# Edge pass: how the GpSimd queue holds its semaphore waits ahead of the indirect gather and scatter-add

A Trainium2 kernel in raw Bass, reviewed for correctness before it was run.

## The reference

~~~python
import numpy as np
import jax
import jax.numpy as jnp
def _softmax(x, axis=-1):
    return jax.nn.softmax(x, axis=axis)
def _gelu(x):
    return jax.nn.gelu(x, approximate=True)
def _silu(x):
    return jax.nn.silu(x)
def _sigmoid(x):
    return jax.nn.sigmoid(x)
def _layernorm(x, axis=-1, eps=1e-05):
    m = jnp.mean(x, axis=axis, keepdims=True)
    v = jnp.var(x, axis=axis, keepdims=True)
    return (x - m) / jnp.sqrt(v + eps)
def _scatter_add(tgt, idx, src, axis=0):
    return tgt.at[idx].add(src)
def _segment_sum(src, seg, n):
    return jax.ops.segment_sum(src, seg, n)
kernel_name = 'mk_gnn_resnorm_d2_gnn_r64_374269'
def setup_inputs(seed: int=0):
    np.random.seed(seed)
    _w = jnp.asarray
    def _rec_inputs():
        import jax
        import jax.numpy as jnp
        _gk = jax.random.key(seed)
        x = -0.0003713 + 1 * jax.random.normal(jax.random.fold_in(_gk, 1), (100000, 128), jnp.float32)
        src = jax.random.randint(jax.random.fold_in(_gk, 2), (50000,), 0, 100000, jnp.int32)
        dst = jax.random.randint(jax.random.fold_in(_gk, 3), (50000,), 0, 100000, jnp.int32)
        _o = jnp.argsort(dst, stable=True)
        src = src[_o]
        dst = dst[_o]
        return (x, src, dst)
    x, src, dst = _rec_inputs()
    def _L0_gnn_setup():
        import jax, jax.numpy as jnp
        import numpy as np
        N_NODES = 100000
        def _sage_conv(x, src, dst, Wl, bl, Wr):
            msg_sum = jax.ops.segment_sum(x[src], dst, num_segments=N_NODES)
            deg = jax.ops.segment_sum(jnp.ones_like(src, dtype=x.dtype), dst, num_segments=N_NODES)
            mean = msg_sum / jnp.maximum(deg, 1.0)[:, None]
            return mean @ Wl.T + bl + x @ Wr.T
        key = jax.random.key(seed)
        ks = jax.random.split(key, 8)
        in_ch, hid, E = (128, 128, 25000)
        x = jax.random.normal(ks[0], (N_NODES, in_ch), dtype=jnp.float32)
        edge_index = jax.random.randint(ks[1], (2, E), 0, N_NODES, dtype=jnp.int64)
        s1 = 1.0 / np.sqrt(in_ch)
        s2 = 1.0 / np.sqrt(hid)
        W1l = jax.random.uniform(ks[2], (hid, in_ch), jnp.float32, -s1, s1)
        b1l = jax.random.uniform(ks[3], (hid,), jnp.float32, -s1, s1)
        W1r = jax.random.uniform(ks[4], (hid, in_ch), jnp.float32, -s1, s1)
        W2l = jax.random.uniform(ks[5], (hid, hid), jnp.float32, -s2, s2)
        b2l = jax.random.uniform(ks[6], (hid,), jnp.float32, -s2, s2)
        W2r = jax.random.uniform(ks[7], (hid, hid), jnp.float32, -s2, s2)
        return {'x': x, 'edge_index': edge_index, 'W1l': W1l, 'b1l': b1l, 'W1r': W1r, 'W2l': W2l, 'b2l': b2l, 'W2r': W2r}
    _L0_gnn_all = _L0_gnn_setup()
    _L0_gnn_in = {k: v for k, v in _L0_gnn_all.items() if k in ('W1l', 'b1l', 'W1r', 'W2l', 'b2l', 'W2r')}
    del _L0_gnn_all
    def _L1_gnn_setup():
        import jax, jax.numpy as jnp
        import numpy as np
        N_NODES = 50000
        N_EDGES = 12500
        D_IN = 128
        HIDDEN = 256
        OUT = HIDDEN // 2
        def _glorot(key, shape):
            fan_in, fan_out = shape
            lim = jnp.sqrt(6.0 / (fan_in + fan_out))
            return jax.random.uniform(key, shape, jnp.float32, -lim, lim)
        def _sage_conv(x, src, dst, Wl, b, Wr):
            n = x.shape[0]
            agg = jax.ops.segment_sum(x[src], dst, num_segments=n)
            cnt = jax.ops.segment_sum(jnp.ones((src.shape[0],), x.dtype), dst, num_segments=n)
            mean = agg / jnp.maximum(cnt, 1.0)[:, None]
            return mean @ Wl + b + x @ Wr
        key = jax.random.key(seed)
        ks = jax.random.split(key, 11)
        x = jax.random.normal(ks[0], (N_NODES, D_IN), jnp.float32)
        edge_index = jax.random.randint(ks[1], (2, N_EDGES), 0, N_NODES, jnp.int64)
        return {'x': x, 'edge_index': edge_index, 'W1l': _glorot(ks[2], (D_IN, HIDDEN)), 'b1': jnp.zeros((HIDDEN,), jnp.float32), 'W1r': _glorot(ks[3], (D_IN, HIDDEN)), 'W2l': _glorot(ks[4], (HIDDEN, HIDDEN)), 'b2': jnp.zeros((HIDDEN,), jnp.float32), 'W2r': _glorot(ks[5], (HIDDEN, HIDDEN)), 'W3l': _glorot(ks[6], (HIDDEN, OUT)), 'b3': jnp.zeros((OUT,), jnp.float32), 'W3r': _glorot(ks[7], (HIDDEN, OUT))}
    _L1_gnn_all = _L1_gnn_setup()
    _L1_gnn_in = {k: v for k, v in _L1_gnn_all.items() if k in ('W1l', 'b1', 'W1r', 'W2l', 'b2', 'W2r', 'W3l', 'b3', 'W3r')}
    del _L1_gnn_all
    return {'x': x, 'src': src, 'dst': dst, 'L0_gnn_W1l': _L0_gnn_in['W1l'], 'L0_gnn_b1l': _L0_gnn_in['b1l'], 'L0_gnn_W1r': _L0_gnn_in['W1r'], 'L0_gnn_W2l': _L0_gnn_in['W2l'], 'L0_gnn_b2l': _L0_gnn_in['b2l'], 'L0_gnn_W2r': _L0_gnn_in['W2r'], 'L1_gnn_W1l': _L1_gnn_in['W1l'], 'L1_gnn_b1': _L1_gnn_in['b1'], 'L1_gnn_W1r': _L1_gnn_in['W1r'], 'L1_gnn_W2l': _L1_gnn_in['W2l'], 'L1_gnn_b2': _L1_gnn_in['b2'], 'L1_gnn_W2r': _L1_gnn_in['W2r'], 'L1_gnn_W3l': _L1_gnn_in['W3l'], 'L1_gnn_b3': _L1_gnn_in['b3'], 'L1_gnn_W3r': _L1_gnn_in['W3r']}
def reference(x, src, dst, L0_gnn_W1l, L0_gnn_b1l, L0_gnn_W1r, L0_gnn_W2l, L0_gnn_b2l, L0_gnn_W2r, L1_gnn_W1l, L1_gnn_b1, L1_gnn_W1r, L1_gnn_W2l, L1_gnn_b2, L1_gnn_W2r, L1_gnn_W3l, L1_gnn_b3, L1_gnn_W3r):
    import jax
    import jax.numpy as jnp
    def _L0_gnn_ref(x, edge_index, W1l, b1l, W1r, W2l, b2l, W2r):
        import jax, jax.numpy as jnp
        import numpy as np
        N_NODES = 100000
        def _sage_conv(x, src, dst, Wl, bl, Wr):
            msg_sum = jax.ops.segment_sum(x[src], dst, num_segments=N_NODES)
            deg = jax.ops.segment_sum(jnp.ones_like(src, dtype=x.dtype), dst, num_segments=N_NODES)
            mean = msg_sum / jnp.maximum(deg, 1.0)[:, None]
            return mean @ Wl.T + bl + x @ Wr.T
        src, dst = (edge_index[0], edge_index[1])
        h = _sage_conv(x, src, dst, W1l, b1l, W1r)
        h = jax.nn.relu(h)
        h = _sage_conv(h, src, dst, W2l, b2l, W2r)
        return h
    def _L1_gnn_ref(x, edge_index, W1l, b1, W1r, W2l, b2, W2r, W3l, b3, W3r):
        import jax, jax.numpy as jnp
        import numpy as np
        N_NODES = 50000
        N_EDGES = 12500
        D_IN = 128
        HIDDEN = 256
        OUT = HIDDEN // 2
        def _glorot(key, shape):
            fan_in, fan_out = shape
            lim = jnp.sqrt(6.0 / (fan_in + fan_out))
            return jax.random.uniform(key, shape, jnp.float32, -lim, lim)
        def _sage_conv(x, src, dst, Wl, b, Wr):
            n = x.shape[0]
            agg = jax.ops.segment_sum(x[src], dst, num_segments=n)
            cnt = jax.ops.segment_sum(jnp.ones((src.shape[0],), x.dtype), dst, num_segments=n)
            mean = agg / jnp.maximum(cnt, 1.0)[:, None]
            return mean @ Wl + b + x @ Wr
        src, dst = (edge_index[0], edge_index[1])
        h = jax.nn.relu(_sage_conv(x, src, dst, W1l, b1, W1r))
        h = jax.nn.relu(_sage_conv(h, src, dst, W2l, b2, W2r))
        h = _sage_conv(h, src, dst, W3l, b3, W3r)
        return h
    edge_index = jnp.stack([src, dst])
    x = _layernorm(x + _L0_gnn_ref(x, edge_index, L0_gnn_W1l, L0_gnn_b1l, L0_gnn_W1r, L0_gnn_W2l, L0_gnn_b2l, L0_gnn_W2r), axis=-1)
    x = _layernorm(x + _L1_gnn_ref(x, edge_index, L1_gnn_W1l, L1_gnn_b1, L1_gnn_W1r, L1_gnn_W2l, L1_gnn_b2, L1_gnn_W2r, L1_gnn_W3l, L1_gnn_b3, L1_gnn_W3r), axis=-1)
    return x
_drawn_inputs = setup_inputs
def setup_inputs(seed=0):
    import zlib
    import numpy as np
    out = dict(_drawn_inputs(seed))
    spreads = {'L1_gnn_b1': (0.0, 0.1), 'L1_gnn_b2': (0.0, 0.1), 'L1_gnn_b3': (0.0, 0.1)}
    factors = {'L0_gnn_b1l': 2.905}
    for name, (base, spread) in spreads.items():
        noise = np.random.default_rng([zlib.crc32(name.encode()), seed]).standard_normal(out[name].shape)
        drawn = base * np.exp(spread * noise) if base else spread * noise
        out[name] = jnp.asarray(drawn.astype(out[name].dtype))
    for name, factor in factors.items():
        out[name] = (out[name] * factor).astype(out[name].dtype)
    return out
~~~

## The kernel before

This version passed the check below.

~~~python
from contextlib import ExitStack
import concourse.bass as bass
from concourse import mybir
ALU = mybir.AluOpType
ACT = mybir.ActivationFunctionType
F32 = mybir.dt.float32
F32R = mybir.dt.float32r
I32 = mybir.dt.int32
P = 128
T = 4
GROUP = P * T
EPS = 1e-5
NOWHERE = 1 << 30
class Signal:
    def __init__(self, sem, step=1):
        self.sem, self.step, self.base = sem, step, 0
    def at(self, k):
        return k * self.step + self.base
    def passed(self, k):
        self.base += k * self.step
class Program:
    def __init__(self, nc, ctx, n_nodes, n_edges):
        self.nc, self.ctx, self.N, self.E = nc, ctx, n_nodes, n_edges
        self.groups = -(-n_nodes // GROUP)
        self.etiles = -(-n_edges // P)
        self.names = {}
        self.stage = "all"
    def signal(self, name, step=1):
        if name not in self.names:
            self.names[name] = Signal(self.ctx.enter_context(self.nc.semaphore(name)), step)
        return self.names[name]
    def sb(self, ctx, name, shape, dt=F32):
        return ctx.enter_context(self.nc.sbuf_tensor(f"{name}_{self.stage}", shape, dt))
    def ps(self, ctx, name, shape=(P, 512), dt=F32):
        return ctx.enter_context(self.nc.psum_tensor(f"{name}_{self.stage}", list(shape), dt))
def constants(pr):
    nc = pr.nc
    c = pr.ctx
    pr.ident = pr.sb(c, "ident", [P, P])
    pr.ones = pr.sb(c, "ones", [1, P])
    s_zero, s_ident, s_ones = pr.signal("ident_zeroed"), pr.signal("ident_ready"), pr.signal("ones_ready")
    with nc.Block() as block:
        @block.gpsimd
        def _(pool):
            pool.memset(pr.ident[:, :], 0.0).then_inc(s_zero.sem, 1)
            pool.memset(pr.ones[:, :], 1.0).then_inc(s_ones.sem, 1)
            pool.wait_ge(s_zero.sem, 1)
            pool.affine_select(out=pr.ident[:, :], in_=pr.ident[:, :], compare_op=ALU.not_equal, fill=1.0,
                               base=0, pattern=[[-1, P]], channel_multiplier=1).then_inc(s_ident.sem, 1)
            pool.wait_ge(s_ident.sem, 1)
            pool.wait_ge(s_ones.sem, 1)
def edge_tables(pr, src, dst):
    nc, E = pr.nc, pr.E
    J = pr.etiles
    C = -(-E // P)
    C += -C % 8
    full = E // C
    rest = E - full * C
    rows_full, rest_q = E // P, E % P
    pr.t_src = pr.sb(pr.ctx, "t_src", [P, J], I32)
    pr.t_out = pr.sb(pr.ctx, "t_out", [P, J], I32)
    pr.t_dst = pr.sb(pr.ctx, "t_dst", [P, J])
    pr.t_rec = pr.sb(pr.ctx, "t_rec", [P, J])
    rec_dram = nc.dram_tensor("rec_scratch", [P * C], F32, kind="Internal").ap()
    src1, dst1 = src, dst
    RB = -(-J // P)
    rec_view = rec_dram
    with ExitStack() as c:
        d_here = pr.sb(c, "d_here", [P, C], I32)
        d_prev = pr.sb(c, "d_prev", [P, C], I32)
        d_next = pr.sb(c, "d_next", [P, C], I32)
        pos = pr.sb(c, "pos", [P, C])
        flag = pr.sb(c, "flag", [P, C])
        first = pr.sb(c, "first", [P, C])
        last = pr.sb(c, "last", [P, C])
        key = pr.sb(c, "key", [P, C])
        rows = pr.sb(c, "rows", [1, 4 * P])
        carry = pr.sb(c, "carry", [P, 2])
        r_src = pr.sb(c, "r_src", [P, RB, P], I32)
        r_dst = pr.sb(c, "r_dst", [P, RB, P], I32)
        r_srcf = pr.sb(c, "r_srcf", [P, RB, P])
        r_dstf = pr.sb(c, "r_dstf", [P, RB, P])
        r_rec = pr.sb(c, "r_rec", [P, RB, P])
        r_end = pr.sb(c, "r_end", [P, RB, P])
        r_out = pr.sb(c, "r_out", [P, RB, P])
        pt = [pr.ps(c, f"pt{i}") for i in range(4)]
        pc = pr.ps(c, "pc")
        s_fill, s_load, s_pos = pr.signal("tab_filled"), pr.signal("tab_loaded", 16), pr.signal("tab_pos")
        s_v, s_pe, s_rec = pr.signal("tab_dve"), pr.signal("tab_pe"), pr.signal("tab_rec", 16)
        block = c.enter_context(nc.Block())
        @block.gpsimd
        def _(pool):
            pool.iota(pos[:, :], pattern=[[1, C]], base=0, channel_multiplier=C,
                      allow_small_or_imprecise_dtypes=True).then_inc(s_pos.sem, 1)
        n_loads = []
        @block.sync
        def _(sp):
            sp.wait_ge(s_fill.sem, 5)
            def load(to, frm):
                sp.dma_start(to, frm).then_inc(s_load.sem, 16)
                n_loads.append(1)
            def scan_layout(tile, shift):
                lo = 1 if shift < 0 else 0
                if shift < 0:
                    load(tile[0:1, 1:C], dst1[0:C - 1].rearrange("(a n) -> a n", a=1))
                a, b = lo, full
                load(tile[a:b, :], dst1[a * C + shift:b * C + shift].rearrange("(p n) -> p n", n=C))
                left = rest - max(shift, 0)
                load(tile[full:full + 1, 0:left],
                     dst1[full * C + shift:full * C + shift + left].rearrange("(a n) -> a n", a=1))
            for tile, shift in ((d_here, 0), (d_prev, -1), (d_next, 1)):
                scan_layout(tile, shift)
            for tile, arr in ((r_src, src1), (r_dst, dst1)):
                for b in range(RB):
                    n = min(P, rows_full - b * P)
                    load(tile[0:n, b, :], arr[b * P * P:(b * P + n) * P].rearrange("(p n) -> p n", n=P))
                b, p = rows_full // P, rows_full % P
                load(tile[p:p + 1, b, 0:rest_q], arr[rows_full * P:E].rearrange("(a n) -> a n", a=1))
            sp.wait_ge(s_v.sem, K_REC)
            sp.dma_start(rec_view.rearrange("(p n) -> p n", n=C), key[:, :]).then_inc(s_rec.sem, 16)
            sp.wait_ge(s_rec.sem, 16)
            for b in range(RB):
                n = min(P, J - b * P)
                sp.dma_start(r_rec[0:n, b, :],
                             rec_view[b * P * P:(b * P + n) * P].rearrange("(p n) -> p n", n=P)
                             ).then_inc(s_rec.sem, 16)
        N_LOADS = len(n_loads)
        @block.vector
        def _(v):
            def step(ins, k):
                ins.then_inc(s_v.sem, 1)
                v.wait_ge(s_v.sem, k)
            for tile in (d_here, d_prev, d_next):
                v.memset(tile[:, :], -1).then_inc(s_fill.sem, 1)
            for tile in (r_src, r_dst):
                v.memset(tile[:, :, :], 0).then_inc(s_fill.sem, 1)
            v.wait_ge(s_load.sem, 16 * N_LOADS)
            v.wait_ge(s_pos.sem, 1)
            step(v.tensor_tensor(flag[:, :], d_here[:, :], d_prev[:, :], ALU.not_equal), 1)
            step(v.tensor_tensor(key[:, :], flag[:, :], pos[:, :], ALU.mult), 2)
            step(v.tensor_tensor_scan(first[:, :], key[:, :], key[:, :], 0.0, ALU.max, ALU.max), 3)
            step(v.tensor_tensor(flag[:, :], d_here[:, :], d_next[:, :], ALU.is_equal), 4)
            step(v.scalar_tensor_tensor(out=key[:, :], in0=flag[:, :], scalar=float(1 << 20),
                                        in1=pos[:, :], op0=ALU.mult, op1=ALU.add), 5)
            step(v.tensor_tensor_scan(last[:, ::-1], key[:, ::-1], key[:, ::-1], float(1 << 22),
                                      ALU.min, ALU.min), 6)
            v.wait_ge(s_pe.sem, 2)
            step(v.tensor_copy(rows[:, 0:2 * P], pc[0:1, 0:2 * P]), 7)
            step(v.tensor_tensor_scan(rows[:, 2 * P:3 * P], rows[:, 0:P], rows[:, 0:P], 0.0,
                                      ALU.max, ALU.max), 8)
            step(v.tensor_tensor_scan(rows[:, 4 * P - 1:3 * P - 1:-1], rows[:, 2 * P - 1:P - 1:-1],
                                      rows[:, 2 * P - 1:P - 1:-1], float(1 << 22), ALU.min, ALU.min), 9)
            step(v.memset(rows[:, 0:2 * P], 0.0), 10)
            step(v.tensor_copy(rows[:, 1:P], rows[:, 2 * P:3 * P - 1]), 11)
            step(v.tensor_scalar(rows[:, P:2 * P], rows[:, P:2 * P], float(1 << 22), None, ALU.add), 12)
            step(v.tensor_copy(rows[:, P:2 * P - 1], rows[:, 3 * P + 1:4 * P]), 13)
            v.wait_ge(s_pe.sem, 4)
            step(v.tensor_copy(carry[:, :], pc[:, 2 * P:2 * P + 2]), 14)
            step(v.tensor_scalar(first[:, :], first[:, :], carry[:, 0:1], None, ALU.max), 15)
            step(v.tensor_scalar(last[:, :], last[:, :], carry[:, 1:2], None, ALU.min), 16)
            step(v.scalar_tensor_tensor(out=flag[:, :], in0=last[:, :], scalar=1.0, in1=first[:, :],
                                        op0=ALU.add, op1=ALU.subtract), 17)
            step(v.tensor_scalar(flag[:, :], flag[:, :], 1.0, None, ALU.max), 18)
            step(v.reciprocal(key[:, :], flag[:, :]), K_REC)
            step(v.tensor_copy(r_srcf[:, :, :], r_src[:, :, :]), 20)
            step(v.tensor_copy(r_dstf[:, :, :], r_dst[:, :, :]), 21)
            step(v.memset(r_end[:, :, :], 0.0), 22)
            step(v.tensor_tensor(r_end[:, :, 0:P - 1], r_dst[:, :, 0:P - 1], r_dst[:, :, 1:P],
                                 ALU.is_equal), 23)
            step(v.scalar_tensor_tensor(out=r_out[:, :, :], in0=r_end[:, :, :], scalar=float(NOWHERE),
                                        in1=r_dstf[:, :, :], op0=ALU.mult, op1=ALU.add), 24)
            v.wait_ge(s_rec.sem, 16 * (1 + RB))
            v.wait_ge(s_pe.sem, 5)
            for n, (table, bank) in enumerate(((pr.t_src, 0), (pr.t_dst, 1), (pr.t_rec, 2), (pr.t_out, 3))):
                step(v.tensor_copy(table[:, :], pt[bank][:, 0:J]), 25 + n)
            v.memset(flag[:, 0:1], 0.0).then_inc(pr.signal("tables_ready").sem, 1)
        @block.tensor
        def _(pe):
            pe.wait_ge(s_v.sem, 6)
            pe.matmul(pc[0:1, 0:P], first[:, C - 1:C], pr.ident[:, :], start=True, stop=True).then_inc(s_pe.sem, 1)
            pe.matmul(pc[0:1, P:2 * P], last[:, 0:1], pr.ident[:, :], start=True, stop=True).then_inc(s_pe.sem, 1)
            pe.wait_ge(s_v.sem, 13)
            for n in range(2):
                pe.matmul(pc[:, 2 * P + n:2 * P + n + 1], rows[:, n * P:(n + 1) * P], pr.ones[:, 0:1],
                          start=True, stop=True).then_inc(s_pe.sem, 1)
            pe.wait_ge(s_v.sem, 24)
            pe.wait_ge(s_rec.sem, 16 * (1 + RB))
            for bank, tile in enumerate((r_srcf, r_dstf, r_rec, r_out)):
                for b in range(RB):
                    n = min(P, J - b * P)
                    mm = pe.transpose(pt[bank][:, b * P:b * P + n], tile[0:n, b, :], pr.ident[0:n, 0:n])
            mm.then_inc(s_pe.sem, 1)
K_REC = 19
def weights(pr, convs):
    nc = pr.nc
    for cv in convs:
        n = cv["name"]
        kt, fo = cv["w"], cv["f_out"]
        cv["l32"] = pr.sb(pr.ctx, f"{n}_l32", [P, kt, fo])
        cv["r_hi"] = pr.sb(pr.ctx, f"{n}_r_hi", [P, kt, fo], F32R)
        cv["r_lo"] = pr.sb(pr.ctx, f"{n}_r_lo", [P, kt, fo], F32R)
        cv["bias"] = pr.sb(pr.ctx, f"{n}_bias", [P, fo])
    with ExitStack() as c:
        raw = pr.sb(c, "w_raw", [P, 2, 512])
        brow = pr.sb(c, "b_row", [1, 256])
        r32 = pr.sb(c, "w_r32", [P, 512])
        pw = [pr.ps(c, f"pw{i}") for i in range(2)]
        pbias = pr.ps(c, "pbias")
        s_in, s_pe, s_out, s_mid = (pr.signal("w_loaded", 16), pr.signal("w_turned"), pr.signal("w_done"),
                                    pr.signal("w_mid"))
        block = c.enter_context(nc.Block())
        @block.sync
        def _(sp):
            for i, cv in enumerate(convs):
                if i:
                    sp.wait_ge(s_out.sem, i)
                kt, fo = cv["w"], cv["f_out"]
                for m, key in enumerate(("Wl", "Wr")):
                    to = raw[:, m, 0:kt * fo].rearrange("p (k n) -> p k n", k=kt)
                    if cv["turned"]:
                        sp.dma_start(raw[:, m, 0:P], cv[key]).then_inc(s_in.sem, 16)
                    else:
                        sp.dma_start(to, cv[key].rearrange("(k p) n -> p k n", p=P)).then_inc(s_in.sem, 16)
                sp.dma_start(brow[:, 0:fo], cv["b"].rearrange("(a n) -> a n", a=1)).then_inc(s_in.sem, 16)
        @block.tensor
        def _(pe):
            for i, cv in enumerate(convs):
                pe.wait_ge(s_in.sem, 48 * (i + 1))
                if i:
                    pe.wait_ge(s_out.sem, i)
                if cv["turned"]:
                    for m in range(2):
                        pe.transpose(pw[m][:, 0:P], raw[:, m, 0:P], pr.ident[:, :])
                pe.matmul(pbias[:, 0:cv["f_out"]], pr.ones[:, :], brow[:, 0:cv["f_out"]], start=True,
                          stop=True).then_inc(s_pe.sem, 1)
        @block.vector
        def _(v):
            for i, cv in enumerate(convs):
                n = cv["w"] * cv["f_out"]
                v.wait_ge(s_pe.sem, i + 1)
                v.wait_ge(s_in.sem, 48 * (i + 1))
                left, right = (pw[0][:, 0:n], pw[1][:, 0:n]) if cv["turned"] else (raw[:, 0, 0:n], raw[:, 1, 0:n])
                flat = lambda t: t[:, :, :].rearrange("p k n -> p (k n)")
                v.tensor_copy(flat(cv["l32"]), left)
                v.tensor_copy(cv["bias"][:, :], pbias[:, 0:cv["f_out"]])
                v.tensor_copy(r32[:, 0:n], right)
                v.tensor_copy(flat(cv["r_hi"]), right).then_inc(s_mid.sem, 1)
                v.wait_ge(s_mid.sem, i + 1)
                v.tensor_tensor(flat(cv["r_lo"]), r32[:, 0:n], flat(cv["r_hi"]).bitcast(F32),
                                ALU.subtract).then_inc(s_out.sem, 1)
def node_base(pr, g):
    return pr.N - GROUP if isinstance(g, int) and g == pr.groups - 1 else g * GROUP
def looped(eng, pr, body, ahead=0):
    G = pr.groups
    body(0)
    body(1)
    with eng.Fori(2, G - 2, 2) as g:
        body(g)
        body(g + 1, 1)
    body(G - 2)
    body(G - 1)
def dense_pass(pr, cv):
    nc, G = pr.nc, pr.groups
    kt, fo = cv["w"], cv["f_out"]
    U = fo // P
    per = T // U
    h, out, res, relu = cv["h"], cv["out"], cv.get("res"), cv["relu"]
    with ExitStack() as c:
        rows_in = pr.sb(c, "rows_in", [P, 2, T, kt * P])
        res_in = pr.sb(c, "res_in", [P, 2, T, fo]) if res is not None else None
        t_hi = pr.sb(c, "t_hi", [P, 2, kt, GROUP], F32R)
        t_lo = pr.sb(c, "t_lo", [P, 2, kt, GROUP], F32R)
        rows_out = pr.sb(c, "rows_out", [P, 2, T, fo])
        turned = [pr.ps(c, f"turned{i}") for i in range(2)]
        product = [pr.ps(c, f"product{i}") for i in range(4)]
        s_in = [pr.signal(f"rows_in{i}", 16) for i in range(2)]
        s_res = [pr.signal(f"res_in{i}", 16) for i in range(2)]
        s_t, s_hi, s_lo = pr.signal("turned_ready"), pr.signal("hi_ready"), pr.signal("lo_ready")
        s_mm, s_sum, s_out = pr.signal("product_ready"), pr.signal("biased"), pr.signal("rows_ready")
        s_st = [pr.signal(f"stored{i}", 16) for i in range(2)]
        block = c.enter_context(nc.Block())
        def each(eng, body):
            body(0, 0, True)
            body(1, 1, True)
            with eng.Fori(1, G // 2 - 1) as i:
                body(i * 2, 0, False)
                body(i * 2 + 1, 1, False)
            body(G - 2, 0, False)
            body(G - 1, 1, False)
        def view(t, g, width):
            n0 = node_base(pr, g)
            return t[bass.ds(n0, GROUP), 0:width].rearrange("(t p) f -> p t f", p=P)
        def half(g):
            return g // 2 if isinstance(g, int) else g // 2
        @block.sync
        def _(sp):
            def load(g, s, first):
                if not first:
                    sp.wait_ge(s_t.sem, s_t.at((g - 1) * kt))
                sp.dma_start(rows_in[:, s, :, :], view(h, g, kt * P)).then_inc(s_in[s].sem, 16)
                if res is not None:
                    if not first:
                        sp.wait_ge(s_out.sem, s_out.at((g - 1) * U))
                    sp.dma_start(res_in[:, s, :, :], view(res, g, fo)).then_inc(s_res[s].sem, 16)
            def store(g, s):
                sp.wait_ge(s_out.sem, s_out.at((g + 1) * U))
                if isinstance(g, int) and g == G - 1:
                    sp.wait_ge(s_st[1 - s].sem, s_st[1 - s].at(G // 2))
                sp.dma_start(view(out, g, fo), rows_out[:, s, :, :]).then_inc(s_st[s].sem, 16)
            load(0, 0, True)
            load(1, 1, True)
            with sp.Fori(0, G // 2 - 2) as i:
                for s in range(2):
                    store(i * 2 + s, s)
                    load(i * 2 + s + 2, s, False)
            for g in range(G - 4, G - 2):
                store(g, g % 2)
                load(g + 2, g % 2, False)
            store(G - 2, 0)
            store(G - 1, 1)
            for s in range(2):
                sp.wait_ge(s_st[s].sem, s_st[s].at(G // 2))
        def count2(g):
            return g // 2
        @block.tensor
        def _(pe):
            def transposes(g, i, s):
                pe.wait_ge(s_in[s].sem, s_in[s].at(i + 1))
                for k in range(kt):
                    n = g * kt + k
                    bank = (s * kt + k) % 2
                    if not (isinstance(g, int) and n < 2):
                        pe.wait_ge(s_lo.sem, s_lo.at(n - 1))
                    for t in range(T):
                        mm = pe.transpose(turned[bank][:, t * P:(t + 1) * P],
                                          rows_in[:, s, t, k * P:(k + 1) * P], pr.ident[:, :])
                    mm.then_inc(s_t.sem, 1)
            def products(g, i, s):
                pe.wait_ge(s_lo.sem, s_lo.at((g + 1) * kt))
                for u in range(U):
                    n = g * U + u
                    bank = product[(s * U + u) % 4]
                    if not (isinstance(g, int) and g * U + u < 2 * U):
                        pe.wait_ge(s_out.sem, s_out.at(n - 2 * U + 1))
                    for tt in range(per):
                        t = u * per + tt
                        to = bank[:, tt * fo:(tt + 1) * fo]
                        cols = slice(t * P, (t + 1) * P)
                        for k in range(kt):
                            pe.matmul(to, t_hi[:, s, k, cols], cv["r_hi"][:, k, :], start=(k == 0), stop=False)
                            pe.matmul(to, t_hi[:, s, k, cols], cv["r_lo"][:, k, :], start=False, stop=False)
                            mm = pe.matmul(to, t_lo[:, s, k, cols], cv["r_hi"][:, k, :], start=False,
                                           stop=(k == kt - 1))
                    mm.then_inc(s_mm.sem, 1)
            transposes(0, 0, 0)
            def both(g, i, s, more):
                if more:
                    transposes(g + 1, i + s, 1 - s)
                products(g, i, s)
            both(0, 0, 0, True)
            both(1, 0, 1, True)
            with pe.Fori(1, G // 2 - 1) as i:
                both(i * 2, i, 0, True)
                both(i * 2 + 1, i, 1, True)
            both(G - 2, G // 2 - 1, 0, True)
            both(G - 1, G // 2 - 1, 1, False)
        @block.scalar
        def _(act):
            def body(g, s, first):
                for k in range(kt):
                    n = g * kt + k
                    act.wait_ge(s_t.sem, s_t.at(n + 1))
                    if not first and k == 0:
                        act.wait_ge(s_mm.sem, s_mm.at((g - 1) * U))
                    act.activation(t_hi[:, s, k, :], turned[(s * kt + k) % 2][:, :],
                                   ACT.Relu if relu else ACT.Copy).then_inc(s_hi.sem, 1)
            each(act, body)
        @block.vector
        def _(v):
            def halves(g, s):
                for k in range(kt):
                    n = g * kt + k
                    v.wait_ge(s_hi.sem, s_hi.at(n + 1))
                    v.scalar_tensor_tensor(out=t_lo[:, s, k, :], in0=turned[(s * kt + k) % 2][:, :],
                                           scalar=0.0, in1=t_hi[:, s, k, :].bitcast(F32),
                                           op0=ALU.max if relu else ALU.add,
                                           op1=ALU.subtract).then_inc(s_lo.sem, 1)
            def sums(g, i, s, first):
                for u in range(U):
                    n = g * U + u
                    v.wait_ge(s_mm.sem, s_mm.at(n + 1))
                    if u == 0 and not first:
                        v.wait_ge(s_st[s].sem, s_st[s].at(i))
                    to = rows_out[:, s, u * per:(u + 1) * per, :]
                    frm = product[(s * U + u) % 4][:, :].rearrange("p (t f) -> p t f", f=fo)
                    bias = cv["bias"][:, :].unsqueeze(1).to_broadcast([P, per, fo])
                    if res is None:
                        v.tensor_tensor(to, frm, bias, ALU.add).then_inc(s_out.sem, 1)
                    else:
                        v.tensor_tensor(to, frm, bias, ALU.add).then_inc(s_sum.sem, 1)
                        v.wait_ge(s_sum.sem, s_sum.at(n + 1))
                        v.wait_ge(s_res[s].sem, s_res[s].at(i + 1))
                        v.tensor_tensor(to, to, res_in[:, s, u * per:(u + 1) * per, :],
                                        ALU.add).then_inc(s_out.sem, 1)
            halves(0, 0)
            halves(1, 1)
            sums(0, 0, 0, True)
            halves(2, 0)
            sums(1, 0, 1, True)
            with v.Fori(1, G // 2 - 1) as i:
                halves(i * 2 + 1, 1)
                sums(i * 2, i, 0, False)
                halves(i * 2 + 2, 0)
                sums(i * 2 + 1, i, 1, False)
            halves(G - 1, 1)
            sums(G - 2, G // 2 - 1, 0, False)
            sums(G - 1, G // 2 - 1, 1, False)
    for s in range(2):
        s_in[s].passed(G // 2)
        s_st[s].passed(G // 2)
        if res is not None:
            s_res[s].passed(G // 2)
    for q in (s_t, s_hi, s_lo):
        q.passed(G * kt)
    for q in (s_mm, s_out) + ((s_sum,) if res is not None else ()):
        q.passed(G * U)
def edge_pass(pr, cv):
    nc, J = pr.nc, pr.etiles
    kt, fo = cv["w"], cv["f_out"]
    h, out, relu = cv["h"], cv["out"], cv["relu"]
    with ExitStack() as c:
        i_src = pr.sb(c, "i_src", [P, 1], I32)
        i_out = pr.sb(c, "i_out", [P, 1], I32)
        dcol = pr.sb(c, "dcol", [P, 1])
        rcol = pr.sb(c, "rcol", [P, 1])
        rows = pr.sb(c, "e_rows", [P, kt * P])
        scaled = pr.sb(c, "e_scaled", [P, kt * P])
        same = pr.sb(c, "e_same", [P, P])
        sums = pr.sb(c, "e_sums", [P, kt, P])
        proj = pr.sb(c, "e_proj", [P, fo])
        p_dst = pr.ps(c, "p_dst")
        p_sum = pr.ps(c, "p_sum")
        p_out = pr.ps(c, "p_out")
        s_idx, s_got, s_add = pr.signal("e_idx"), pr.signal("e_gathered", 16), pr.signal("e_added", 16)
        s_v, s_pe, tables = pr.signal("e_dve"), pr.signal("e_pe"), pr.signal("tables_ready")
        block = c.enter_context(nc.Block())
        @block.gpsimd
        def _(pool):
            turn = pool.alloc_register(f"turn_{pr.stage}")
            bound = pool.to_reg(pr.N - 1)
            with pool.Fori(0, J) as j:
                pool.wait_ge(s_idx.sem, s_idx.at(j + 1))
                pool.reg_mov(turn, j)
                pool.indirect_dma_start(rows[:, :], None, h, bass.IndirectOffsetOnAxis(ap=i_src[:, :], axis=0),
                                        bounds_check=bound, oob_is_err=False).then_inc(s_got.sem, 16)
                pool.wait_ge(s_v.sem, s_v.at(4 * j + 4))
                pool.wait_ge(s_add.sem, s_add.at(j))
                pool.reg_mov(turn, j)
                pool.indirect_dma_start(out, bass.IndirectOffsetOnAxis(ap=i_out[:, :], axis=0), proj[:, :], None,
                                        bounds_check=bound, oob_is_err=False,
                                        compute_op=ALU.add).then_inc(s_add.sem, 16)
            pool.wait_ge(s_add.sem, s_add.at(J))
        @block.vector
        def _(v):
            def tile(j, first):
                col = bass.ds(j, 1)
                if not first:
                    v.wait_ge(s_add.sem, s_add.at(j))
                v.tensor_copy(i_src[:, :], pr.t_src[:, col])
                v.tensor_copy(rcol[:, :], pr.t_rec[:, col])
                v.tensor_copy(dcol[:, :], pr.t_dst[:, col])
                v.tensor_copy(i_out[:, :], pr.t_out[:, col]).then_inc(s_idx.sem, 1)
                v.wait_ge(s_idx.sem, s_idx.at(j + 1))
                v.wait_ge(s_got.sem, s_got.at(j + 1))
                v.tensor_scalar(scaled[:, :], rows[:, :], rcol[:, :], 0.0 if relu else None, ALU.mult,
                                ALU.max if relu else ALU.bypass).then_inc(s_v.sem, 1)
                v.wait_ge(s_pe.sem, s_pe.at(3 * j + 1))
                v.tensor_scalar(same[:, :], p_dst[:, 0:P], dcol[:, :], None, ALU.is_equal).then_inc(s_v.sem, 1)
                v.wait_ge(s_pe.sem, s_pe.at(3 * j + 2))
                v.tensor_copy(sums[:, :, :].rearrange("p k n -> p (k n)"), p_sum[:, 0:kt * P]).then_inc(s_v.sem, 1)
                v.wait_ge(s_pe.sem, s_pe.at(3 * j + 3))
                v.tensor_copy(proj[:, :], p_out[:, 0:fo]).then_inc(s_v.sem, 1)
            tile(0, True)
            with v.Fori(1, J) as j:
                tile(j, False)
        @block.tensor
        def _(pe):
            with pe.Fori(0, J) as j:
                pe.wait_ge(s_idx.sem, s_idx.at(j + 1))
                pe.matmul(p_dst[:, 0:P], dcol[:, :].to_broadcast([P, P]), pr.ident[:, :], start=True,
                          stop=True).then_inc(s_pe.sem, 1)
                pe.wait_ge(s_v.sem, s_v.at(4 * j + 2))
                for k in range(kt):
                    mm = pe.matmul(p_sum[:, k * P:(k + 1) * P], scaled[:, k * P:(k + 1) * P], same[:, :],
                                   start=True, stop=True)
                mm.then_inc(s_pe.sem, 1)
                pe.wait_ge(s_v.sem, s_v.at(4 * j + 3))
                for k in range(kt):
                    mm = pe.matmul(p_out[:, 0:fo], sums[:, k, :], cv["l32"][:, k, :], start=(k == 0),
                                   stop=(k == kt - 1))
                mm.then_inc(s_pe.sem, 1)
    s_idx.passed(J)
    s_got.passed(J)
    s_add.passed(J)
    s_v.passed(4 * J)
    s_pe.passed(3 * J)
def norm_pass(pr, frm, to):
    nc, G = pr.nc, pr.groups
    with ExitStack() as c:
        rows = pr.sb(c, "n_rows", [P, 2, T, P])
        done = pr.sb(c, "n_done", [P, 2, T, P])
        stats = pr.sb(c, "n_stats", [P, 2, T, 6])
        mv = pr.sb(c, "n_mv", [P, 2, T, 2])
        eps = pr.sb(c, "n_eps", [P, 1])
        std = pr.sb(c, "n_std", [P, 2, T, 1])
        rstd = pr.sb(c, "n_rstd", [P, 2, T, 1])
        s_in = [pr.signal(f"n_in{i}", 16) for i in range(2)]
        s_st = [pr.signal(f"n_st{i}", 16) for i in range(2)]
        s_eps, s_bn, s_mv, s_sd, s_rs, s_y = [pr.signal(x) for x in ("n_eps", "n_bn", "n_mv", "n_sd", "n_rs", "n_y")]
        block = c.enter_context(nc.Block())
        def view(t, g):
            return t[bass.ds(node_base(pr, g), GROUP), :].rearrange("(t p) f -> p t f", p=P)
        def each(eng, body):
            body(0, 0, 0)
            body(1, 0, 1)
            with eng.Fori(1, G // 2 - 1) as i:
                body(i * 2, i, 0)
                body(i * 2 + 1, i, 1)
            body(G - 2, G // 2 - 1, 0)
            body(G - 1, G // 2 - 1, 1)
        @block.sync
        def _(sp):
            def load(g, i, s):
                if not (isinstance(i, int) and i == 0):
                    sp.wait_ge(s_y.sem, s_y.at(g - 1))
                sp.dma_start(rows[:, s, :, :], view(frm, g)).then_inc(s_in[s].sem, 16)
            each(sp, load)
        @block.scalar
        def _(act):
            act.wait_ge(s_eps.sem, s_eps.at(1))
            def body(g, i, s):
                act.wait_ge(s_mv.sem, s_mv.at(g + 1))
                act.activation(std[:, s, :, 0], mv[:, s, :, 1], ACT.Sqrt, bias=eps[:, :]).then_inc(s_sd.sem, 1)
                act.wait_ge(s_y.sem, s_y.at(g + 1))
                if isinstance(g, int) and g == G - 1:
                    act.wait_ge(s_st[1 - s].sem, s_st[1 - s].at(G // 2))
                act.dma_start(view(to, g), done[:, s, :, :]).then_inc(s_st[s].sem, 16)
            each(act, body)
            for s in range(2):
                act.wait_ge(s_st[s].sem, s_st[s].at(G // 2))
        @block.vector
        def _(v):
            v.memset(eps[:, :], EPS).then_inc(s_eps.sem, 1)
            def body(g, i, s):
                v.wait_ge(s_in[s].sem, s_in[s].at(i + 1))
                for t in range(T):
                    ins = v.bn_stats(stats[:, s, t, :], rows[:, s, t, :])
                ins.then_inc(s_bn.sem, 1)
                v.wait_ge(s_bn.sem, s_bn.at(g + 1))
                v.memset(rstd[:, s, :, 0], 0.0)
                for t in range(T):
                    ins = v.bn_aggr(mv[:, s, t, :], stats[:, s, t, :])
                ins.then_inc(s_mv.sem, 1)
                v.wait_ge(s_sd.sem, s_sd.at(g + 1))
                v.reciprocal(rstd[:, s, :, 0], std[:, s, :, 0]).then_inc(s_rs.sem, 1)
                v.wait_ge(s_rs.sem, s_rs.at(g + 1))
                if not (isinstance(i, int) and i == 0):
                    v.wait_ge(s_st[s].sem, s_st[s].at(i))
                for t in range(T):
                    ins = v.tensor_scalar(done[:, s, t, :], rows[:, s, t, :], mv[:, s, t, 0:1], rstd[:, s, t, :],
                                          ALU.subtract, ALU.mult)
                ins.then_inc(s_y.sem, 1)
            each(v, body)
    for s in range(2):
        s_in[s].passed(G // 2)
        s_st[s].passed(G // 2)
    s_eps.passed(1)
    for q in (s_bn, s_mv, s_sd, s_rs, s_y):
        q.passed(G)
def build(nc, x, src, dst, a_wl1, a_b1, a_wr1, a_wl2, a_b2, a_wr2, b_wl1, b_b1, b_wr1, b_wl2, b_b2, b_wr2,
          b_wl3, b_b3, b_wr3, out):
    N = x.shape[0]
    def scratch(name, width):
        return nc.dram_tensor(name, [N, width], F32, kind="Internal").ap()
    h1, o1, x1 = scratch("h1", 128), scratch("o1", 128), scratch("x1", 128)
    g1, g2, o2 = scratch("g1", 256), scratch("g2", 256), scratch("o2", 128)
    with ExitStack() as ctx:
        pr = Program(nc, ctx, N, src.shape[0])
        convs = [
            dict(name="a1", h=x, out=h1, relu=False, w=1, f_out=128, turned=True, Wl=a_wl1, Wr=a_wr1, b=a_b1),
            dict(name="a2", h=h1, out=o1, relu=True, w=1, f_out=128, turned=True, Wl=a_wl2, Wr=a_wr2, b=a_b2,
                 res=x),
            dict(name="b1", h=x1, out=g1, relu=False, w=1, f_out=256, turned=False, Wl=b_wl1, Wr=b_wr1, b=b_b1),
            dict(name="b2", h=g1, out=g2, relu=True, w=2, f_out=256, turned=False, Wl=b_wl2, Wr=b_wr2, b=b_b2),
            dict(name="b3", h=g2, out=o2, relu=True, w=2, f_out=128, turned=False, Wl=b_wl3, Wr=b_wr3, b=b_b3,
                 res=x1),
        ]
        constants(pr)
        edge_tables(pr, src, dst)
        weights(pr, convs)
        for cv in convs:
            pr.stage = cv["name"]
            dense_pass(pr, cv)
            edge_pass(pr, cv)
            if cv["name"] == "a2":
                norm_pass(pr, o1, x1)
            if cv["name"] == "b3":
                norm_pass(pr, o2, out)
_INS = ["x", "src", "dst", "L0_gnn_W1l", "L0_gnn_b1l", "L0_gnn_W1r", "L0_gnn_W2l", "L0_gnn_b2l", "L0_gnn_W2r",
        "L1_gnn_W1l", "L1_gnn_b1", "L1_gnn_W1r", "L1_gnn_W2l", "L1_gnn_b2", "L1_gnn_W2r", "L1_gnn_W3l",
        "L1_gnn_b3", "L1_gnn_W3r"]
def kernel(**inputs):
    import numpy as _np
    import concourse.bacc as _bacc
    from concourse import mybir as _mybir
    from concourse.bass_utils import run_bass_kernel_spmd as _run
    nc = _bacc.Bacc("TRN2", target_bir_lowering=False, num_devices=1)
    arrays, args = {}, []
    for name in _INS:
        a = _np.ascontiguousarray(inputs[name])
        arrays[f"in_{name}_dram"] = a
        args.append(nc.dram_tensor(f"in_{name}_dram", a.shape, _mybir.dt.from_np(a.dtype), kind="ExternalInput").ap())
    shape = inputs["x"].shape
    args.append(nc.dram_tensor("out_0_dram", shape, F32, kind="ExternalOutput").ap())
    build(nc, *args)
    r = _run(nc, [arrays], core_ids=[0])
    return r.results[0]["out_0_dram"]
~~~

## The change

In the per-edge-tile loop, the GpSimd queue must finish its semaphore waits before it issues the indirect gather of source rows and the indirect accumulate into the output. The version before placed a register move between the waits and each indirect DMA. This version places a real GpSimd instruction there, a one-element multiply of `pr.ones` into a small scratch tensor `held`, so that the waits belong to an engine instruction standing ahead of the DMA in the same queue. The data flow, semaphore counts and arithmetic are meant to stay as they were.

~~~diff
--- before.py
+++ after.py
@@ -437,26 +437,28 @@
         scaled = pr.sb(c, "e_scaled", [P, kt * P])
         same = pr.sb(c, "e_same", [P, P])
         sums = pr.sb(c, "e_sums", [P, kt, P])
         proj = pr.sb(c, "e_proj", [P, fo])
+        held = pr.sb(c, "e_held", [1, 1])
         p_dst = pr.ps(c, "p_dst")
         p_sum = pr.ps(c, "p_sum")
         p_out = pr.ps(c, "p_out")
         s_idx, s_got, s_add = pr.signal("e_idx"), pr.signal("e_gathered", 16), pr.signal("e_added", 16)
         s_v, s_pe, tables = pr.signal("e_dve"), pr.signal("e_pe"), pr.signal("tables_ready")
         block = c.enter_context(nc.Block())
         @block.gpsimd
         def _(pool):
-            turn = pool.alloc_register(f"turn_{pr.stage}")
+            def carrier(pool):
+                pool.tensor_tensor(held[:, :], pr.ones[:, 0:1], pr.ones[:, 0:1], ALU.mult)
             bound = pool.to_reg(pr.N - 1)
             with pool.Fori(0, J) as j:
                 pool.wait_ge(s_idx.sem, s_idx.at(j + 1))
-                pool.reg_mov(turn, j)
+                carrier(pool)
                 pool.indirect_dma_start(rows[:, :], None, h, bass.IndirectOffsetOnAxis(ap=i_src[:, :], axis=0),
                                         bounds_check=bound, oob_is_err=False).then_inc(s_got.sem, 16)
                 pool.wait_ge(s_v.sem, s_v.at(4 * j + 4))
                 pool.wait_ge(s_add.sem, s_add.at(j))
-                pool.reg_mov(turn, j)
+                carrier(pool)
                 pool.indirect_dma_start(out, bass.IndirectOffsetOnAxis(ap=i_out[:, :], axis=0), proj[:, :], None,
                                         bounds_check=bound, oob_is_err=False,
                                         compute_op=ALU.add).then_inc(s_add.sem, 16)
             pool.wait_ge(s_add.sem, s_add.at(J))
~~~

## The check

The check is the build for the chip, then a run in the instruction-level simulator with its race detector on. The run must end, and the outputs must be finite and agree with the reference within bounds. The ways it can end:

A. it passes
B. a data race: two accesses to the same memory (SBUF, PSUM or DRAM) that nothing orders, a PSUM bank conflict among them
C. a semaphore race: a wait that different increments can meet, or an increment or clear that is not ordered with a wait and can change what the wait sees
D. deadlock or hang: instructions wait on each other for ever, whether the build finds the cycle, the simulator stops, or the run times out
E. NaN or inf turns up in an output or on the way
F. wrong values: finite, but they differ from the reference by more than the check allows
G. a read of memory that was never written or still holds another tile's data, or an access out of bounds
H. the build refuses the kernel: no space, an operand or instruction that the hardware rules do not allow, or a check of the builder such as low-precision accumulation
I. the chip stops the program with an error

## The review, before the run

The change touches only the GpSimd stream of `edge_pass`. It has one new SBUF tensor, `held`, and one new reader of `pr.ones`. No semaphore is added.

**Least trusted place: `held` itself.** `pool.tensor_tensor(held[:, :], pr.ones[:, 0:1], pr.ones[:, 0:1], ALU.mult)` runs twice per trip. With E = 50000, J = 391, so a stage has 782 writes to the same 4 bytes, none with a `then_inc`. Between two writes stand an indirect DMA and a wait such as `pool.wait_ge(s_v.sem, s_v.at(4 * j + 4))`. That wait descends from the DMA's `s_got`, which strictly proves the DMA landed, not the earlier multiply.

What orders the writes is the GpSimd FIFO. Partition 0 belongs to one Q7 core, which works in order. The Trainium skill's GPSIMD Engine Reference describes the hazard between consecutive Pool instructions as a read of partitions that another core wrote. Here the core is the same, the hazard is write after write, the value is always 1.0, and nothing reads `held`. A detector that demands a semaphore even for same-queue write after write would report it. No passing line settles that, because the older code separates such pairs with waits.

**Do the waits still guard the DMAs?**
- The gather reads `i_src` and writes `rows`. `s_idx.at(j + 1)` follows the index copies.
- Trip j's vector copies follow `s_add.at(j)`, so the previous scatter has landed and its `i_out` and `proj` are free.
- The scatter reads `proj` and `i_out`. `s_v.at(4 * j + 4)` follows the fourth vector increment of the trip.
- If a wait is folded into the next instruction, it now sits on a Pool engine instruction. The indirect DMA is software-generated on the same Q7 cores and queued behind it, so it cannot overtake. If waits stay separate, nothing changes. A model that let the DMA trigger pass a waiting engine instruction would expose `i_src` and `proj`; this is the second doubt.

**Counts.** Per trip there is `s_idx` 1, `s_got` 16, `s_v` 4, `s_pe` 3 and `s_add` 16. The closing `passed(J)`, `passed(4 * J)` and `passed(3 * J)` calls match. The carrier increments nothing, so no wait can be met early and no cycle is added. On trip 0, `s_add.at(0)` equals the stage's base and is already met.

**`pr.ones`.** It is filled in `constants`, where the pool waits `s_ones` before the block ends. No later code writes it. The tensor engine's reads of it in earlier blocks are harmless.

**Reuse of `held` after the stage.** The last carrier has no semaphore, and the next pass lays new buffers over that address. The earlier code already relies on block exit for this case. In `weights`, the last `r_lo` subtract reads `r32`, and nobody waits for its final `s_out`. The first `dense_pass` then lets ScalarE write `t_hi` over those bytes, assuming stack allocation. That passed, so block exit appears to order outstanding engine work.

**Build rules.** All operands are fp32 [1,1] in SBUF, starting at partition 0, and none is in PSUM, which GpSimd cannot reach. An fp32 `mult` on GpSimd is ordinary. VectorE already carries register-valued waits on compute instructions in its loop. Names are unique per stage through `pr.sb`, space grows by a negligible amount, and the `turn` register is freed.

**Uninitialised reads and numerics.** `held` is written only. The gather, scaling, equality matrix, projection and accumulate are unchanged. `NOWHERE` rows are still dropped by `bounds_check=bound, oob_is_err=False`. The shared port with VectorE costs time, not correctness.

Both suspicions concern how strictly same-queue order is modelled. Hardware order closes them, and the rest is unchanged from a passing version.

A 0.61, B 0.28, C 0.02, D 0.03, E 0.01, F 0.01, G 0.01, H 0.02, I 0.01

Forecast: A

## The result

The version failed with a data race.

~~~text
RaceCondition: Single-core race (core 0)
WRITE(e_held_a1) without proper synchronization with prior op WRITE(e_held_a1) which is Pool instruction #11, but this WRITE is only synchronized with Pool instructions through #10.
Prior Instruction I-628 :  PL TensorTensor wait:S[e_idx]>=R[Pool_tmp_625] out=[dt.float32@e_held_a1_set:[[1, 1], [1, 1]]] in=[dt.float32@ones_all_set:[[128, 1], [1, 1]], dt.float32@ones_all_set:[[128, 1], [1, 1]]] op=AluOpType.mult 
Current Instruction I-638 :  PL TensorTensor wait:S[e_added]>=R[Pool_tmp_635] out=[dt.float32@e_held_a1_set:[[1, 1], [1, 1]]] in=[dt.float32@ones_all_set:[[128, 1], [1, 1]], dt.float32@ones_all_set:[[128, 1], [1, 1]]] op=AluOpType.mult 
~~~

## The repair

A later version passed the same check. Against the failing version:

~~~diff
--- before.py
+++ after.py
@@ -173,7 +173,6 @@
             v.wait_ge(s_pe.sem, 5)
             for n, (table, bank) in enumerate(((pr.t_src, 0), (pr.t_dst, 1), (pr.t_rec, 2), (pr.t_out, 3))):
                 step(v.tensor_copy(table[:, :], pt[bank][:, 0:J]), 25 + n)
-            v.memset(flag[:, 0:1], 0.0).then_inc(pr.signal("tables_ready").sem, 1)
         @block.tensor
         def _(pe):
             pe.wait_ge(s_v.sem, 6)
@@ -443,21 +442,22 @@
         p_sum = pr.ps(c, "p_sum")
         p_out = pr.ps(c, "p_out")
         s_idx, s_got, s_add = pr.signal("e_idx"), pr.signal("e_gathered", 16), pr.signal("e_added", 16)
-        s_v, s_pe, tables = pr.signal("e_dve"), pr.signal("e_pe"), pr.signal("tables_ready")
+        s_v, s_pe, s_held = pr.signal("e_dve"), pr.signal("e_pe"), pr.signal("e_held")
         block = c.enter_context(nc.Block())
         @block.gpsimd
         def _(pool):
-            def carrier(pool):
-                pool.tensor_tensor(held[:, :], pr.ones[:, 0:1], pr.ones[:, 0:1], ALU.mult)
+            def carrier(n):
+                pool.wait_ge(s_held.sem, s_held.at(n))
+                pool.tensor_tensor(held[:, :], pr.ones[:, 0:1], pr.ones[:, 0:1], ALU.mult).then_inc(s_held.sem, 1)
             bound = pool.to_reg(pr.N - 1)
             with pool.Fori(0, J) as j:
                 pool.wait_ge(s_idx.sem, s_idx.at(j + 1))
-                carrier(pool)
+                carrier(2 * j)
                 pool.indirect_dma_start(rows[:, :], None, h, bass.IndirectOffsetOnAxis(ap=i_src[:, :], axis=0),
                                         bounds_check=bound, oob_is_err=False).then_inc(s_got.sem, 16)
                 pool.wait_ge(s_v.sem, s_v.at(4 * j + 4))
                 pool.wait_ge(s_add.sem, s_add.at(j))
-                carrier(pool)
+                carrier(2 * j + 1)
                 pool.indirect_dma_start(out, bass.IndirectOffsetOnAxis(ap=i_out[:, :], axis=0), proj[:, :], None,
                                         bounds_check=bound, oob_is_err=False,
                                         compute_op=ALU.add).then_inc(s_add.sem, 16)
@@ -502,6 +502,7 @@
                                    stop=(k == kt - 1))
                 mm.then_inc(s_pe.sem, 1)
     s_idx.passed(J)
+    s_held.passed(2 * J)
     s_got.passed(J)
     s_add.passed(J)
     s_v.passed(4 * J)
~~~

## Which parts matter

Each of these was run through the same check:

- only the part of the repair at lines 176 to 176 (from `v.memset(flag[:, 0:1], 0.0).then_inc(pr.signal("tables_ready").sem, 1)`) of the failing version: failed with a data race, as before
- only the part of the repair at lines 446 to 446 (from `s_v, s_pe, tables = pr.signal("e_dve"), pr.signal("e_pe"), pr.signal("`) of the failing version: failed with a data race, as before
- the repair without its part at lines 176 to 176 (from `v.memset(flag[:, 0:1], 0.0).then_inc(pr.signal("tables_ready").sem, 1)`) of the failing version: passed the check
- the repair without its part at lines 505 to 505 (from `s_got.passed(J)`) of the failing version: failed with a data race, as before

## Why

**The fault.** The helper `carrier` issues `pool.tensor_tensor(held[:, :], pr.ones[:, 0:1], pr.ones[:, 0:1], ALU.mult)` with no `then_inc`. Each trip of `with pool.Fori(0, J) as j` calls it twice, and both calls write the same fp32 word of `held`. With J = 391 that is 782 writes per stage, and no semaphore records that any of them finished.

**How the message comes about.** The tool names I-628 as the earlier write. It carries `wait:S[e_idx]`, so it is the multiply before the gather. The later write, I-638, carries `wait:S[e_added]`, so it is the multiply before the scatter-add. The builder has attached a preceding wait to each multiply.

Between them the queue issues the gather and then waits on `s_v.at(4 * j + 4)` and `s_add.at(j)`. The first wait leads back through VectorE to `s_got`, which the gather increments on completion. That shows the DMA landed and the VectorE and TensorE work was done. It does not show that the multiply issued before the DMA was done. `s_add` is likewise incremented only by the scatter-add.

No increment therefore leads from Pool instruction #11 to the second multiply. The detector says so: `only synchronized with Pool instructions through #10`. Here it does not accept issue order in the GpSimd queue as order between two writes.

The step from one trip's second multiply to the next trip's first has no completion signal of the multiply either. The message reports only the pair above.

**What the repair does.** The new `carrier(n)` waits on `s_held.at(n)` and ends in `.then_inc(s_held.sem, 1)`. Calls `2 * j` and `2 * j + 1` number the multiplies 0 to 781, so multiply n starts only after n completions. This is a real completion order, not a suppressed check.

`s_held.passed(2 * J)` is also needed. `pr.signal("e_held")` returns the same `Signal` object in all five stages. After the first stage the semaphore stands at 782. Without this line `base` stays 0, so the next stage's waits for 0 to 781 are already met and order nothing. The run of the repair without this line failed with a data race. Its message is not printed, so the stage in which it arose is an inference from the code.

The line that creates `s_held` is required, since the other lines use the name. Alone it adds no wait and no increment, and that run failed as before.

**What has nothing to do with it.** Removing the `tables_ready` memset in `edge_tables` did not matter: alone it still failed, and the repair without it passed. Dropping the unused name `tables` is tidying.

**Not settled.** No run shows the change to `carrier` separately from the rest. The message does not say what Pool instruction #10 is, nor the trip. Nothing shown tells whether the carrier was needed at all; the earlier version passed with `pool.reg_mov(turn, j)` in its place.

## On a chip

Harm on a chip is unlikely, so this looks like an objection of the checker alone: by the code every write stores 1.0 and nothing reads `held`. The Trainium skill's GPSIMD Engine Reference places the hazard between consecutive Pool instructions in reads across different Q7 cores, while partition 0 belongs to one core, which takes up its next instruction after its share of the last. No chip run is shown.

## The review in hindsight

The review found the cause and then forecast A, with 0.28 on B. It counted 782 writes with no `then_inc`, saw that the chain through `s_got` "strictly proves the DMA landed, not the earlier multiply", and said that a detector asking for a semaphore "would report it".

The step that went wrong is "What orders the writes is the GpSimd FIFO", repeated in "Hardware order closes them". The check includes a race detector, so the question was what the detector accepts. The review leaned on its accepting queue order, and argued from one core and equal values, which bear on harm to results.

It also wrote "No passing line settles that, because the older code separates such pairs with waits", and treated that as neutral. It was evidence against passing. On GpSimd, `constants` puts `pool.wait_ge(s_zero.sem, 1)` between the memset and the `affine_select` of `ident`. On VectorE, the `step` helper waits for its own increment between the memset of `rows[:, 0:2 * P]` and the copy into `rows[:, 1:P]`. In both places the passing kernel spends a completion wait on an overlap within one engine, and `carrier` was a new overlap on GpSimd without one. (Its accumulating matmuls on TensorE do write one PSUM region with no wait between them.)

## What to carry to other kernels

When an instruction is added only for its place in a queue, treat its output as a buffer like any other: before a second write to the same bytes, look for a wait that covers the completion of the first. The race detector asked for one here, on one GpSimd queue and with the same value. A semaphore raised by a DMA issued after that instruction, with neither a wait for the instruction's completion nor a drain between the two, does not show that the instruction finished. When a counting semaphore is shared between stages, advance its base by the exact count each stage adds, since with a base left too low the next stage's waits can be met before they begin.
